# A change to a kernel

A Trainium2 kernel in raw Bass. Each change is traced through the code before it is run; then its result is given, and at the end why.

## The inputs

From the reference program:

~~~python
kernel_name = 'mk_decoder_preln_d2_seqx_r8_2ca469'
~~~

The reference program's inputs, by name, type and shape:

~~~text
x: float32 [8, 256, 256]
ctx_2048: float32 [8, 64, 256]
mask_BxSx4224_bf0: bool [8, 256, 528]
L0_attn_wq: float32 [256, 256]
L0_attn_bq: float32 [256]
L0_attn_wk: float32 [256, 256]
L0_attn_bk: float32 [256]
L0_attn_wv: float32 [256, 256]
L0_attn_bv: float32 [256]
L0_attn_wo: float32 [256, 256]
L0_attn_bo: float32 [256]
L0_xattn_wq: float32 [256, 256]
L0_xattn_wk: float32 [256, 256]
L0_xattn_wv: float32 [256, 256]
L0_xattn_wo: float32 [256, 256]
L0_ffn_router_weight: float32 [8, 256]
L0_ffn_w_in: float32 [8, 1024, 256]
L0_ffn_w_out: float32 [8, 256, 512]
L0_ffn_bias: float32 [256]
L1_attn_Wq: float32 [16, 256, 16]
L1_attn_bq: float32 [16, 16]
L1_attn_Wk: float32 [4, 256, 16]
L1_attn_bk: float32 [4, 16]
L1_attn_Wv: float32 [4, 256, 16]
L1_attn_bv: float32 [4, 16]
L1_xattn_Wq: float32 [256, 256]
L1_xattn_bq: float32 [256]
L1_xattn_Wkv: float32 [256, 512]
L1_xattn_bkv: float32 [512]
L1_xattn_Wp: float32 [256, 256]
L1_xattn_bp: float32 [256]
L1_ffn_w_router: float32 [256, 16]
L1_ffn_we1: float32 [16, 256, 128]
L1_ffn_we3: float32 [16, 256, 128]
L1_ffn_we2: float32 [16, 128, 256]
L1_ffn_ws1: float32 [256, 512]
L1_ffn_ws3: float32 [256, 512]
L1_ffn_ws2: float32 [512, 256]
~~~

## The kernel

This version passes the check below. Parts that the changes do not touch are left out, as marked.

~~~python
from contextlib import ExitStack
import numpy as np
import concourse.bass as bass
from concourse import mybir
F32 = mybir.dt.float32
BF = mybir.dt.bfloat16
I32 = mybir.dt.int32
ALU = mybir.AluOpType
ACT = mybir.ActivationFunctionType
AX = mybir.AxisListType.X
MAGIC = 12582912.0
BIG = 3.0e38
LN255 = float(np.log(255.0))
B, S, D, H, T = 8, 256, 256, 16, 16
class Signals:
# ... lines 16 to 20 left out
    def up(self, kind, *ix, by=1):
        if kind not in self.sem:
            self.sem[kind] = self.ctx.enter_context(self.nc.semaphore("s_" + kind))
        n = self.count.get(kind, 0) + by
        self.count[kind] = n
        if self.building:
            assert self.value[(kind, *ix)] == n, (kind, ix)
        else:
            assert (kind, *ix) not in self.value, (kind, ix)
            self.value[(kind, *ix)] = n
        return self.sem[kind], by
    def landing(self, kind, *ix):
        return self.up(kind, *ix, by=16)
    def at(self, kind, *ix):
        if any(type(i) is int and i < 0 for i in ix):
            return None
        if not self.building:
            return None
        return kind, self.value[(kind, *ix)]
class Queue:
    def __init__(self, e, sig, own):
        self.e, self.sig, self.seen, self.own, self.n = e, sig, {}, own, 0
    def wait_ge(self, *events):
        for ev in events:
            if ev is None:
                continue
            kind, v = ev
            if self.seen.get(kind, 0) < v:
                self.seen[kind] = v
                self.e.wait_ge(self.sig.sem[kind], v)
    def step(self):
        self.n += 1
        return self.sig.up(self.own, self.n)
    def chain(self):
        return self.sig.at(self.own, self.n) if self.n else None
class Tally:
    def same(self, *a, **k):
# ... lines 58 to 64 stand in the diff
    def __init__(self, sig):
        self.sig, self.of = sig, {}
        self.restart()
    def restart(self):
        self.until, self.turn = [[] for _ in range(8)], {}
    def take(self, ring, key, until):
        n = self.turn.get(ring, 0)
        self.turn[ring] = n + 1
        b = ring[n % len(ring)]
        before, self.until[b] = self.until[b], until
        self.of[key] = b
        return b, [self.sig.at(*k) for k in before]
def bc(ap, dim, n):
    shape = list(ap.shape)
    ix = tuple(slice(None) for _ in range(dim)) + (None,)
    return ap[ix].to_broadcast(shape[:dim] + [n] + shape[dim:])
# ... lines 81 to 93 left out
def decoder(nc, I, out):
    with ExitStack() as ctx:
        sig = Signals(nc, ctx)
        up, landing, at = sig.up, sig.landing, sig.at
        banks = Banks(sig)
        def sb(name, shape, dt=F32):
            return ctx.enter_context(nc.sbuf_tensor(name, shape, dt))
        PS = [ctx.enter_context(nc.psum_tensor(f"ps{i}", [128, 512], F32)) for i in range(8)]
        PB = [p[:, :].bitcast(BF) for p in PS]
        x = sb("x", [128, T, D])
        xnT = sb("xnT", [128, 2, T * 128])
        xn = sb("xn", [128, 2, D])
        st = sb("st", [128, T, 6])
        mv = sb("mv", [128, T, 2])
        ve = sb("ve", [128, T])
        rstd = sb("rstd", [128, T])
        half = sb("half", [128, 1])
        upb = sb("upb", [128, 128], BF)
        oneb = sb("oneb", [128, 128], BF)
        slotc = sb("slotc", [128, 1])
# ... lines 114 to 120 stand in the diff
        ctxNw = sb("ctxN", [128, 8 * D])
        ctxV, ctxQ = ctxNw[:, 0:1024].rearrange("p (c d) -> p c d", c=4), halves(ctxNw[:, 1024:2048])
        work = sb("work", [128, 9700])
        SM = sb("SM", [128, 5392])
        RS = 2048 + 128
        NROW = 16 * RS + 128
        XS = nc.dram_tensor("xs_scratch", (NROW, D), F32, kind="Internal").ap()
        YS = nc.dram_tensor("ys_scratch", (79 * 128, D), F32, kind="Internal").ap()
        small = Work(SM, 0, 5136)
        w_att = [halves(small(1536)), halves(W[:, 18464:19232])]
        b_qk = [small(4), W[:, 19232:19235]]
        b_v = [small(256), W[:, 19235:19299]]
# ... lines 133 to 135 left out
        win0, wout0 = halves(W[:, 0:16384]), W[:, 16384:24576]
        we13, we2 = halves(W[:, 0:8192]), W[:, 8192:12288]
        ws13, ws2 = halves(W[:, 12288:14336]), W[:, 14336:15360].rearrange("p (c n) -> p c n", c=4)
        w_r1 = halves(W[:, 15360:15392])
        o = 15392
        wq1, wkv, wp1 = halves(W[:, o:o + 512]), halves(W[:, o + 512:o + 1536]), halves(W[:, o + 1536:o + 2048])
        bq1, bkv, bp1 = W[:, o + 2048:o + 2304], W[:, o + 2304:o + 2816], W[:, o + 2816:o + 3072]
        zt256, sloti = SM[:, 5136:5392], work[:, 9364:9365].bitcast(I32)
        xall = [work[:, 5604:9700].rearrange("p (t n) -> p t n", t=T), W[:, 19616:23712].rearrange("p (t n) -> p t n", t=T)]
        Lg = [work[:, 5476:5604].rearrange("p (t n) -> p t n", t=T), ctxNw[:, 1608:1864].rearrange("p (t n) -> p t n", t=T)]
        kM = SM[:, 0:4096].bitcast(BF).rearrange("p (h n) -> p h n", h=H)
        Vq = ctxNw[:, 1024:1536].bitcast(BF).rearrange("p (c n) -> p c n", c=4)
        sv = ctxNw[:, 1536:1540]
        def rows_of(name):
            return I[name].rearrange("(k p) n -> p k n", p=128)
        def spread(name):
            v = I[name]
            return bass.AP(v.tensor, v.offset, [[0, 128]] + [list(p) for p in v.ap])
        def pair_mms(q, out_, pairs, start=True):
            n = len(pairs)
            for i, (l, r) in enumerate(pairs):
                mm = q.e.matmul(out_, l, r, start=start and i == 0, stop=i == n - 1, skip_group_check=True)
# ... lines 158 to 179 left out
        def ln_norm1(q, s, t, base=()):
# ... lines 181 to 183 left out
            q.wait_ge(at("rstd", s, t), at("ve", s, t), *base)
# ... lines 185 to 189 left out
        def ln_pow(q, s, p):
            for t in (2 * p, 2 * p + 1):
                ln_pow1(q, s, t)
        def ln_norm(q, s, p, base=()):
            for t in (2 * p, 2 * p + 1):
                ln_norm1(q, s, t, base)
# ... lines 196 to 224 left out
        def ends(s):
            if s == 0:
                return []
            if s == 1:
                return [at("x_a0", T - 1), at("f1t", 0, B - 1, 1), at("ps2", 0, B - 1, 3, 2), at("pv", 0, B - 1, 3),
# ... lines 230 to 234 left out
            if s == 4:
                return [at("x_a1", T - 1), at("f1t", 1, B - 1, 1), at("ps2", 1, B - 1, 3, 2), at("pv", 1, B - 1, 3)]
            return [at("x_c1", T - 1), at("c1_s", T - 1, H - 1), at("c1_ot", T - 1), at("c1_o", T - 1)]
        def y_stored(L):
            NT, NY = ((39, 2), (79, 4))[L]
# ... lines 240 to 245 left out
        class Attention:
            def __init__(self, L):
                self.L = L
                wk = Work(work, 0, 9364)
                wb, wc = (Work(W, 12288, 24576), None) if L == 0 else (Work(W, 19616, 24576), Work(W, 4096, 8192))
                self.NK = NK = 16 if L == 0 else 4
                self.per, self.KR = H // NK, 128 if L == 0 else 64
                if L == 0:
                    qk = [wb(2048) for _ in range(6)]
                    self.qw, self.kw = qk[0:3], qk[3:6]
                else:
                    self.qw, self.kw = [wb(2048), wb(2048), wc(2048)], [wb(512), wc(512), wc(512)]
                self.qs = [v.bitcast(BF).rearrange("p (h n) -> p h n", h=H) for v in self.qw]
# ... lines 259 to 264 stand in the diff
                self.rf = [aux[:, 512 * w:512 * w + 256 * m] for w, m in enumerate(self.MT)]
                self.V4 = [wk(NK * 64).rearrange("p (j h d) -> p j h d", j=2, d=32) for _ in range(2)]
                self.m = wk(32).rearrange("p (j h) -> p j h", j=2)
                self.mr = wk(32).rearrange("p (j h) -> p j h", j=2)
                self.NPw = wk(128, BF).rearrange("p (j n) -> p j n", j=2)
                self.NP = self.NPw[:, :, 0:48].rearrange("p j (c h) -> p j c h", c=3)
                self.mT = wk(128, BF)
                self.PT = [wk(512) for _ in range(6)]
                self.OT = wk(1024).rearrange("p (g n) -> p g n", g=4)
                self.rc = [wk(16) for _ in range(2)]
                self.On = [wk(256) for _ in range(2)]
                self.OnT = [halves(wk(256)) if L == 0 else None for _ in range(2)]
                self.DQ = nc.dram_tensor(f"q_parts{L}", (2, 3, 128, 512), BF, kind="Internal").ap()
                self.DK = nc.dram_tensor(f"k_parts{L}", (2, 3, self.KR, 512 if L == 0 else 256), BF, kind="Internal").ap()
                self.rp, self.rs, self.r2, self.ro = (0, 1, 6), (2, 3), (4, 5), (7,)
                self.ln = 0 if L == 0 else 3
                self.base = lambda: ends(0 if L == 0 else 3)
# ... lines 282 to 284 left out
            def kinds(self, g, kind):
                return ([4 * g + 2 * kind, 4 * g + 2 * kind + 1], 256, 0) if kind < 2 else ([4 * g + i for i in range(4)], 128, 1)
            def pt(self, b, g, kind):
                return self.PT[(12 * b + 3 * g + kind) % 6]
# ... lines 289 to 291 left out
            def next_ln(self, i):
                return (self.ln, i + 3) if i + 3 < B else (self.ln + 1, i + 2 - B) if B - 2 <= i < B else None
# ... lines 294 to 310 left out
            def pe_scores(self, q, b, u):
                L, qs, ks, NA = self.L, self.qs[b % 3], self.ks[b % 3], self.NA
                j, h0, n, w = self.group(u)
                bk, free = banks.take(self.rs, ("s1", L, b, u), [("mx", L, b, u)])
                q.wait_ge(at("stack", L, b, 5), at("rows", L, 2), at("consts", "all"), *free)
                for i in range(n):
                    h = h0 + i
                    q.e.matmul(PS[bk][:, w * i:w * i + w], qs[0:NA, h, 128 * j:128 * j + 128], ks[0:NA, h // self.per, 0:w],
                               start=i == 0, stop=False, skip_group_check=True)
                ov = PS[bk][:, :].rearrange("p (i n) -> p i n", i=n)
                q.e.matmul(ov[:, :, w - 128:w], idb[:, :], bc(maskQ[:, :], 1, n), start=False, stop=True,
                           skip_group_check=True).then_inc(*up("s1", L, b, u))
            def pe_fold(self, q, b):
                L = self.L
                bk, free = banks.take(self.rp, ("fold", L, b), [("mT", L, b)])
                q.wait_ge(at("NP", L, b), *free)
                for j in range(2):
# ... lines 328 to 343 stand in the diff
                    bk, free = banks.take(self.ro, ("pv", L, b, g // 2), [("OT", L, b, g + 1)])
                    q.wait_ge(*free)
# ... lines 346 to 355 stand in the diff
                mm.then_inc(*up("pv", L, b, g))
            def pe_fin1(self, q, b, j):
                L = self.L
                bk, free = banks.take(self.rp, ("f1t", L, b, j), [("On", L, b, j)])
                q.wait_ge(at("OT", L, b, 3), *free)
                for g in range(4):
                    mm = q.e.transpose(PS[bk][:, 128 * g:128 * g + 128], self.OT[:, g, 128 * j:128 * j + 128], idf[:, :])
# ... lines 363 to 373 left out
            def tensor(self, q):
# ... lines 375 to 377 left out
                for i in range(-2, B + 1):
# ... lines 379 to 400 left out
                    for u in range(12):
# ... lines 402 to 411 left out
                        if u == 7 and self.next_ln(i):
                            ln_turn(q, *self.next_ln(i), rp)
# ... lines 414 to 430 left out
            def dve_v(self, q, b):
                L, n = self.L, 16 * self.NK
                q.wait_ge(at("vv", L, b), at("ones", L), at("pv", L, b - 2, 3), *self.w_in())
                ps = PS[banks.of["vv", L, b]][:, 0:2 * n].rearrange("p (j h d) -> p j h d", j=2, d=16)
                q.e.tensor_tensor(self.V4[b % 2][:, :, :, 0:16], ps, bc(heads(b_v[L], 16), 1, 2), ALU.add).then_inc(*up("V", L, b))
            def dve_max(self, q, b, u):
                L = self.L
                j, h0, n, w = self.group(u)
                q.wait_ge(at("s1", L, b, u), *self.base())
                ov = PS[banks.of["s1", L, b, u]][:, :].rearrange("p (i n) -> p i n", i=n)
                q.e.tensor_reduce(self.m[:, j, h0:h0 + n], ov, AX, ALU.max).then_inc(*up("mx", L, b, u))
# ... lines 442 to 451 left out
            def dve_fin1(self, q, b, j):
                L, e = self.L, q.e
                ov = heads(PS[banks.of["f1t", L, b, j]][:, :], 32)
                q.wait_ge(at("f1t", L, b, j), *self.base())
                e.reciprocal(self.rc[j], ov[:, :, 16]).then_inc(*q.step())
                q.wait_ge(q.chain(), at("f2t", b - 1, j) if L == 0 else at("x_a1", 2 * b - 2 + j))
                e.tensor_tensor(heads(self.On[j], 16), ov[:, :, 0:16], bc(self.rc[j], 2, 16), ALU.mult).then_inc(*up("On", L, b, j))
# ... lines 459 to 462 left out
            def vector(self, q):
# ... lines 464 to 470 left out
                q.wait_ge(*self.base())
                e.memset(self.NPw, 0.0).then_inc(*q.step())
                for i in range(-2, B + 1):
# ... lines 474 to 496 left out
                    for u in range(12):
                        if n and u < 8:
                            self.dve_max(q, i + 1, u + 4)
                        if u == 2 and self.next_ln(i):
                            s, p = self.next_ln(i)
# ... lines 502 to 505 left out
                        if u == 5 and self.next_ln(i):
                            ln_norm(q, *self.next_ln(i))
# ... lines 508 to 513 left out
            def act_hi(self, q, b, w):
                L, P = self.L, self.MP[w]
                q.wait_ge(at("qk", L, b, w), at("wr", L, b - 1, 1), *self.w_in(), *self.base())
# ... lines 517 to 526 left out
            def act_mT(self, q, b):
                L = self.L
                q.wait_ge(at("fold", L, b), at("mrow", L, b - 1, 2), *self.base())
                q.e.copy(self.mT[0:48, :], PB[banks.of["fold", L, b]][0:48, 0:256]).then_inc(*up("mT", L, b))
            def act_exp(self, q, b, g, kind):
                L, n = self.L, 4 * b + g - 2
                q.wait_ge(at("ps2", L, b, g, kind), at("pv", L, n // 4, n % 4), *self.base())
                q.e.activation(self.pt(b, g, kind), PS[banks.of["ps2", L, b, g, kind]][:, :], ACT.Exp, scale=0.25).then_inc(
                    *up("exp", L, b, g, kind))
            def act_out(self, q, b, g):
                L = self.L
                q.wait_ge(at("pv", L, b, g), at("f1t", L, b - 1, 1), *self.base())
# ... lines 539 to 543 left out
            def scalar(self, q):
# ... lines 545 to 547 left out
                for i in range(-2, B + 1):
# ... lines 549 to 557 left out
                    for u in range(12):
                        if b:
                            self.act_exp(q, i, u // 3, u % 3)
                        if f and L == 0 and u in (2, 3):
                            self.act_fin2(q, i - 1, u - 2)
                        if b and u == 9:
                            self.act_out(q, i, 1)
                        if u == 8 and self.next_ln(i):
                            ln_copy(q, *self.next_ln(i))
                        self.beside(i, u, kv)
# ... lines 568 to 573 stand in the diff
                    q.wait_ge(at("On", 1, b, j), at("x_e", 0, t, 1), at("xn", 3, t))
                    q.e.tensor_tensor(x[:, t, :], x[:, t, :], self.On[j], ALU.add).then_inc(*up("x_a1", t))
            def pool_fin2(self, q, b, j):
                t = 2 * b + j
                q.wait_ge(*x_ready(0, t), at("w_o0", "b"), at("xn", 0, t))
                q.e.tensor_tensor(x[:, t, :], x[:, t, :], b_o0, ALU.add).then_inc(*up("xa0", t))
            def gpsimd(self, q):
# ... lines 581 to 584 left out
                ln_pow(q, self.ln, 0)
# ... lines 586 to 588 left out
                q.wait_ge(*self.base())
# ... lines 590 to 592 left out
                for i in range(2):
                    for j in range(2):
                        e.memset(self.V4[i][:, j, :, 16:17], 1.0).then_inc(*(up("ones", L) if (i, j) == (1, 1) else q.step()))
                kv = [kv_pool(q)] if L == 1 else []
                for i in range(-2, B + 1):
                    if i >= 1:
                        for j in range(2):
                            (self.pool_fin1 if L == 1 else self.pool_fin2)(q, i - 1, j)
                    if self.next_ln(i):
                        s, p = self.next_ln(i)
# ... lines 603 to 610 stand in the diff
                    if self.L == 0:
                        q.e.dma_start(self.qw[i][96:102, :], I["c_rows"][0:6, :]).then_inc(*landing("rows", 0, 2 * i - 6))
# ... lines 613 to 618 stand in the diff
                q.wait_ge(at("stack", L, b - 2, 5))
                for c, made in enumerate(("hi", "mid", "lo")):
                    q.wait_ge(at(made, L, b, 0), at(made, L, b, 1))
                    q.e.dma_start(DQ[c], self.part[0][c]).then_inc(*landing("wr", L, b, c - 4))
                    q.e.dma_start(DK[c], self.part[1][c][0:self.MP[1], :]).then_inc(*landing("wr", L, b, c - 1))
                def rows(D, c, n):
                    size = D.shape[1] * D.shape[2]
                    return bass.AP(D.tensor, D[c].offset, [[size // 16, 16 * n], [1, size // 16]])
                q.wait_ge(at("wr", L, b, 1), at("stack", L, b - 1, 5), at("ps2", L, b - 3, 3, 2))
                for k, (slot, c) in enumerate(((0, 0), (1, 0), (2, 0), (3, 1), (4, 1), (5, 2))):
                    q.e.dma_start(ks[16 * slot:16 * slot + 16, :, :], rows(DK, c, 1)).then_inc(*landing("stack", L, b, k - 9))
                for k, (slot, n) in enumerate(((0, 3), (3, 2), (5, 1))):
                    q.e.dma_start(qs[16 * slot:16 * slot + 16 * n, :, :], rows(DQ, 0, n)).then_inc(*landing("stack", L, b, 3 + k))
            def sp_max(self, q, b):
                L, qs, NA = self.L, self.qs[b % 3], self.NA
                q.wait_ge(at("mT", L, b))
                for c in range(3):
                    q.e.dma_start(qs[NA + c:NA + c + 1, :, :], self.mT[16 * c:16 * c + 16, :]).then_inc(*landing("mrow", L, b, c))
            def sync(self, q, beside):
# ... lines 638 to 643 stand in the diff
                    if i + 1 < B:
                        if i + 1 >= 0:
                            self.sp_max(q, i + 1)
        def mix_tensor(q, ring):
            wq, wk, wv, wo = [w_xa[:, :, 256 * i:256 * i + 256] for i in range(4)]
            for _ in range(9):
                yield
            for name, l, r in (("kq", wk, wq), ("vo", wv, wo)):
# ... lines 652 to 656 left out
                for _ in range(4):
                    yield
            for mt in range(2):
# ... lines 660 to 662 left out
                for _ in range(4):
                    yield
            for c in range(2):
# ... lines 666 to 671 left out
                for _ in range(4):
                    yield
        def mix_scalar(q):
            to = {"kq": w_kq, "vo": w_vo, 0: ctxQ[:, 0, :], 1: ctxQ[:, 1, :], 2: ctxV[:, 0:2, :], 3: ctxV[:, 2:4, :]}
            for _ in range(9):
                yield
            for name, dst in to.items():
# ... lines 679 to 681 left out
                for _ in range(4):
                    yield
        class Cross0:
            def __init__(self):
                wk = Work(work, 0, 9700)
                self.KK = [halves(wk(640)) for _ in range(2)]
                self.V = [halves(wk(512)) for _ in range(2)]
                self.Pm = [[wk(384) for _ in range(2)] for _ in range(2)]
# ... lines 690 to 816 left out
            def gpsimd(self, q):
                self.pool_front(q, 0)
                for b in range(B):
                    if b:
                        ln_pow(q, 2, b - 1)
                    if b + 2 < B:
                        ln_pow(q, 1, b + 2)
# ... lines 824 to 828 left out
        class Experts:
            def __init__(self, L):
                self.L = L
                self.NE, self.K, self.NT, self.NC = (8, 2, 39, 4) if L == 0 else (16, 4, 79, 1)
                NE, K, NT = self.NE, self.K, self.NT
                self.HD = HD = 128 * self.NC
# ... lines 835 to 840 left out
                self.selb = wr(T * NE // 2, BF).rearrange("p (t e) -> p t e", e=NE)
                self.cb = wr((T + 1) * NE // 2, BF).rearrange("p (t e) -> p t e", e=NE)
# ... lines 843 to 851 left out
                self.ce, self.cf, self.endt, self.shift = [wk(NE) for _ in range(4)]
                self.col, self.offrow = wk(2), wk(256)[0:1, :].bitcast(I32)
                self.tails = wk(NE)[0:1, :].bitcast(I32)
                self.offs, self.rows = self.offrow[:, 0:128], self.offrow[:, 128:256]
                self.XB = [wk(256) for _ in range(self.NX)]
                self.XT = [halves(wk(256)) for _ in range(2)]
# ... lines 858 to 862 left out
                self.Ub = [wk(HD) for _ in range(2)]
                self.UT = [wk(HD) for _ in range(2)]
                self.YB = [wk(256) for _ in range(self.NY)]
                if L == 1:
                    self.sU = [wk(512) for _ in range(4)]
                    self.sS = [wk(512) for _ in range(2)]
# ... lines 869 to 874 left out
                self.base = lambda: ends(2 if L == 0 else 5)
                self.w_in = lambda: [at("w_m0", "d")] if L == 0 else [at("w_m1", "1")]
            def pe_slots(self, q):
                L, NT, NC, HD = self.L, self.NT, self.NC, self.HD
                regs = {}
                for i in range(NT + 3):
# ... lines 881 to 887 left out
                    if 1 <= i <= NT:
# ... lines 889 to 898 left out
                        for c in range(n):
                            for k in range(2):
                                mm = q.e.matmul(PS[bks[c]][:, 0:N], self.XT[s % 2][:, k, :],
                                                w[:, k, bass.ds(regs[s] + 512 * c if c else regs[s], N)],
                                                start=k == 0, stop=k == 1, skip_group_check=True)
                        mm.then_inc(*up("up", L, s))
                    if 2 <= i <= NT + 1:
# ... lines 906 to 908 left out
                        for c in range(NC):
                            mm = q.e.transpose(PS[bk][:, 128 * c:128 * c + 128], self.Ub[s % 2][:, 128 * c:128 * c + 128], idf[:, :])
                        mm.then_inc(*up("u_t", L, s))
                    if i >= 3:
# ... lines 913 to 916 left out
                        for c in range(NC):
                            mm = q.e.matmul(PS[bk][:, 0:256], self.UT[s % 2][:, 128 * c:128 * c + 128],
                                            w[:, bass.ds(regs[s] + 256 * c if c else regs[s], 256)],
                                            start=c == 0, stop=c == NC - 1, skip_group_check=True)
# ... lines 921 to 923 left out
            def pe_rank(self, q, p, ring):
# ... lines 925 to 927 left out
                q.e.matmul(PS[b][:, 0:2 * NE], upb[:, :], self.selb[:, 2 * p:2 * p + 2, :].rearrange("p t e -> p (t e)"),
                           start=True, stop=False, skip_group_check=True)
                q.e.matmul(PS[b][:, 0:2 * NE], oneb[:, :], self.cb[:, 2 * p:2 * p + 2, :].rearrange("p t e -> p (t e)"),
                           start=False, stop=True, skip_group_check=True).then_inc(*up("rank", L, p))
# ... lines 932 to 997 left out
            def dve_rank_b(self, q, p):
# ... lines 999 to 1001 left out
                e.tensor_tensor(Ia[:, ts, :], PS[banks.of["rank", L, p]][:, 0:2 * self.NE].rearrange("p (t e) -> p t e", t=2),
                                bc(self.base1, 1, 2), ALU.add).then_inc(*up("rank_d", L, p))
# ... lines 1004 to 1013 left out
            def dve_route(self, q):
# ... lines 1015 to 1020 left out
                ln_norm(q, self.ln, B - 1, self.base())
# ... lines 1022 to 1024 left out
                q.wait_ge(at("tot", L), *self.base())
# ... lines 1026 to 1052 left out
            def dve_gates(self, q):
# ... lines 1054 to 1068 left out
                e.scalar_tensor_tensor(out=G, in0=G, scalar=1.0 if L == 0 else 0.8, in1=bc(self.s1[:, 1, :], 2, NE),
# ... lines 1070 to 1082 left out
                e.tensor_tensor(Ib, Ia, bc(self.shift, 1, T), ALU.add).then_inc(*q.step())
# ... lines 1084 to 1094 left out
            def dve_slots(self, q):
                L, NT, HD = self.L, self.NT, self.HD
                gates = [self.dve_gates(q)]
                for i in range(1, NT + 3):
# ... lines 1099 to 1104 left out
                    if 2 <= i <= NT + 1:
                        s = i - 2
                        q.wait_ge(at("u_t", L, s), at("down", L, s - 2), *self.base())
# ... lines 1108 to 1110 left out
            def y_copy(self, q, s, by, copy):
                L, i = self.L, s % self.NY
                if self.y_by(s) == by:
                    q.wait_ge(at("down", L, s), at(f"st{i}", L, s - self.NY), *self.base())
                    copy(self.YB[i], PS[banks.of["down", L, s]][:, 0:256]).then_inc(*up(by, L, s))
            def dve_shared(self, q, blk):
                for c in range(4):
                    q.wait_ge(at("sh_s", blk, c), at("sh_b", blk, c), at("sh_o", 4 * blk - 1), *self.base())
# ... lines 1119 to 1147 left out
            def scalar(self, q):
                L, NT, HD = self.L, self.NT, self.HD
# ... lines 1150 to 1153 left out
                for i in range(NT + 3):
# ... lines 1155 to 1157 left out
                    if i < NT:
                        s = i
                        q.wait_ge(at("x_t", L, s), at("up", L, s - 2), *self.base())
                        q.e.copy(self.XT[s % 2], halves(PS[banks.of["x_t", L, s]][:, 0:256])).then_inc(*up("xT", L, s))
                    if 1 <= i <= NT:
                        s = i - 1
                        q.wait_ge(at("up", L, s), at("u_t", L, s - 2), *self.base())
# ... lines 1165 to 1170 left out
            def act_shared(self, q, blk):
                for c in range(4):
                    q.wait_ge(at("sh_a", blk, c), at("sh_m", blk, c - 2) if c > 1 else at("sh_m", blk - 1, c + 2), *self.base())
                    q.e.activation(self.sS[c % 2], PS[banks.of["sh_a", blk, c]][:, :], ACT.Silu).then_inc(*up("sh_s", blk, c))
                    yield
            def pool_scatter(self, q, p):
                L, K = self.L, self.K
                for t in (2 * p, 2 * p + 1):
                    for j in range(K):
                        q.wait_ge(at("idx", L, p), at("xn", self.ln, t))
                        q.e.indirect_dma_start(XS, bass.IndirectOffsetOnAxis(ap=self.idx[:, t, j:j + 1], axis=0),
                                               xall[L][:, t, :], None).then_inc(*landing("sc", L, t, j))
                        yield
            def gpsimd(self, q):
                L, K = self.L, self.K
                ln_pow(q, self.ln, B - 1)
                steps([self.pool_scatter(q, B - 1)], 99)
                if L == 0:
                    q.wait_ge(*self.base())
# ... lines 1190 to 1196 left out
            def fetch(self, q, t):
# ... lines 1198 to 1200 left out
                for j in range(K):
                    q.e.indirect_dma_start(self.YG[(K * t + j) % len(self.YG)], None, YS[0:128 * self.NT, :],
                                           bass.IndirectOffsetOnAxis(ap=self.idy[:, t, j:j + 1], axis=0)).then_inc(*landing(f"g{t % 4}", L, t, j))
            def sync(self, q):
                L, NT, NX, NY = self.L, self.NT, self.NX, self.NY
                def load(s):
                    q.wait_ge(at("sc", L, T - 1, self.K - 1), at("zt", L, self.NE - 1), at("offs", L))
                    row = q.e.value_load(self.rows[0:1, s:s + 1], min_val=0, max_val=self.row_max)
                    q.wait_ge(at("x_t", L, s - NX), *self.base())
                    q.e.dma_start(self.XB[s % NX], XS[bass.ds(row, 128), :]).then_inc(*landing(f"ld{s % NX}", L, s))
                q.wait_ge(at("tails", L), at("zt", 0, 7) if L else at("dummy", 1))
                for i in range(self.NE):
                    row = q.e.value_load(self.tails[0:1, i:i + 1], min_val=0, max_val=self.NE * RS - 128)
                    q.e.dma_start(XS[bass.ds(row, 128), :], zt256).then_inc(*landing("zt", L, i))
                for i in range(NX - 1):
                    load(i)
                for i in range(NT + 3):
                    if i + NX - 1 < NT:
                        load(i + NX - 1)
                    if i >= 3:
                        s = i - 3
                        q.wait_ge(at(self.y_by(s), L, s))
                        q.e.dma_start(YS[128 * s:128 * s + 128, :], self.YB[s % NY]).then_inc(*landing(f"st{s % NY}", L, s))
        kvw = Work(W, 0, 12288)
        kv_f, kv_am, kv_s, kv_r = kvw(512), kvw(16), kvw(16), kvw(16)
        K3 = kvw(512, BF).rearrange("p (h c) -> p h c", c=64)
        vT, vq = halves(kvw(1024)), halves(kvw(512, BF))
        def kv_base():
            return ends(3)
        def kv_tensor(q, ring):
            for c in range(4):
# ... lines 1232 to 1240 left out
                for _ in range(12):
# ... lines 1242 to 1244 left out
                for g in range(8):
                    mm = q.e.transpose(PB[bk][:, 128 * g:128 * g + 128], K3[:, 2 * g:2 * g + 2, :].rearrange("p h c -> p (h c)"), idb[:, :])
                mm.then_inc(*up("kv_k", c))
                yield
            for _ in range(6):
# ... lines 1250 to 1252 left out
            for c in range(4):
                for m in range(2):
                    mm = q.e.transpose(PB[bk][:, 256 * c + 128 * m:256 * c + 128 * m + 128], vq[:, m, 128 * c:128 * c + 128], idb[:, :])
            mm.then_inc(*up("kv_q"))
        def kv_vector(q):
# ... lines 1258 to 1260 left out
            for c in range(4):
# ... lines 1262 to 1273 left out
                for _ in range(9):
# ... lines 1275 to 1302 left out
        def kv_pool(q):
# ... lines 1304 to 1306 left out
            for c in range(4):
                for _ in range(5):
                    yield
                q.wait_ge(at("kv_r", c))
                e.tensor_tensor(k3, k3, bc(kv_r, 2, 16), ALU.mult).then_inc(*q.step())
# ... lines 1312 to 1319 left out
                e.tensor_tensor(k3, k3, bc(kv_s, 2, 16), ALU.mult).then_inc(*q.step())
# ... lines 1321 to 1334 left out
        def kv_scalar(q):
            for c in range(4):
# ... lines 1337 to 1339 left out
                for _ in range(13):
                    yield
        class Cross1:
            def __init__(self):
                wk = Work(work, 0, 8460)
                self.am, self.qf = wk(16), wk(256)
                self.Q3 = wk(512, BF).rearrange("p (h c) -> p h c", c=64)
                self.q3T = [wk(512, BF).rearrange("p (g n) -> p g n", g=8) for _ in range(2)]
                self.sq, self.nsq = [wk(16) for _ in range(2)], [wk(16) for _ in range(2)]
                self.rq, self.s4, self.mm, self.nb = wk(16), wk(16), wk(16), wk(16)
                self.se, self.rs = [wk(16) for _ in range(2)], wk(16)
                self.ee = [wk(1024) for _ in range(3)]
                self.ei = [wk(512, BF) for _ in range(2)]
                self.aT = [wk(512, BF) for _ in range(3)]
                self.On, self.OnT = wk(256), halves(wk(256))
                self.r1, self.r2, self.r3, self.bO = (0, 1), (2, 3, 4, 5), (6,), (7,)
                self.N = H * T
                self.rounds = [divmod(i, H) for i in range(H * (T + 3))]
            def unit(self, n):
                return divmod(n, H) if n >= 0 else (-1, -1)
# ... lines 1360 to 1369 left out
            def pe_qt(self, q, t):
                bk, free = banks.take(self.r1, ("c1_qt", t), [("c1_q3", t)])
                q.wait_ge(at("c1_Q3", t), *free)
                for g in range(8):
                    mm = q.e.transpose(PB[bk][:, 128 * g:128 * g + 128], self.Q3[:, 2 * g:2 * g + 2, :].rearrange("p h c -> p (h c)"), idb[:, :])
# ... lines 1375 to 1379 left out
            def pe_turn(self, q, n):
                bk, free = banks.take(self.r3, ("c1_at", n), [("c1_aT", n)])
                q.wait_ge(at("c1_ei", n), *free)
                for c in range(8):
                    mm = q.e.transpose(PB[bk][:, 128 * c:128 * c + 128], self.ei[n % 2][:, 128 * c:128 * c + 128], idb[:, :])
                mm.then_inc(*up("c1_at", n))
            def pe_pv(self, q, t, hp):
                n = 8 * t + hp
                if hp == 0:
                    _, free = banks.take(self.bO, ("c1_pv", t), [("c1_On", t)])
                    q.wait_ge(*free)
                q.wait_ge(at("c1_aT", n), at("kv_Vq"))
                for h in (2 * hp, 2 * hp + 1):
                    for c in range(4):
                        mm = q.e.matmul(PS[7][:, 16 * h:16 * h + 16], self.aT[n % 3][:, 512 * (h % 2) + 128 * c:512 * (h % 2) + 128 * c + 128],
                                        Vq[:, c, 16 * h:16 * h + 16], start=h == 0 and c == 0, stop=c == 3, skip_group_check=True)
# ... lines 1396 to 1436 left out
            def dve_queries(self, q, t):
# ... lines 1438 to 1448 left out
                q.wait_ge(q.chain(), at("c1_exp", t - 2, H - 1))
                e.tensor_scalar(self.sq[t % 2], s4, 0.25, None, ALU.mult).then_inc(*q.step())
# ... lines 1451 to 1454 left out
                e.tensor_tensor(q3, q3, bc(rq, 2, 16), ALU.mult).then_inc(*q.step())
# ... lines 1456 to 1464 left out
            def dve_on(self, q, t):
                q.wait_ge(at("c1_rs", t), at("c1_pv", 8 * t + 7), at("c1_ot", t - 1))
                q.e.tensor_tensor(heads(self.On, 16), heads(PS[7][:, 0:256], 16), bc(self.rs, 2, 16), ALU.mult).then_inc(*up("c1_On", t))
            def vector(self, q):
# ... lines 1469 to 1477 left out
                for i, (t, h) in enumerate(self.rounds):
# ... lines 1479 to 1488 left out
                    if h == 8 and 1 <= t < T + 1:
                        q.wait_ge(at("c1_exp", t - 1, H - 1))
# ... lines 1491 to 1509 left out
            def act_q3T(self, q, t):
                q.wait_ge(at("c1_qt", t), at("c1_s", t - 2, H - 1), *ends(4))
                q.e.copy(self.q3T[t % 2], PB[banks.of["c1_qt", t]].rearrange("p (g n) -> p g n", g=8)).then_inc(*up("c1_q3", t))
            def act_exp(self, q, t, h):
                n = H * t + h
                q.wait_ge(at("c1_nb", t, h), at("c1_ei", n // 2 - 3), at("c1_rs", t - 2))
                q.e.activation(self.ee[n // 2 % 3][:, 512 * (h % 2):512 * (h % 2) + 512], PS[banks.of["c1_s", t, h]][:, :], ACT.Exp, bias=self.nb[:, h:h + 1],
                               scale=self.sq[t % 2][:, h:h + 1], accum_out=self.se[t % 2][:, h:h + 1]).then_inc(*up("c1_exp", t, h))
# ... lines 1518 to 1535 left out
            def pool_Q3(self, q, t):
                q.wait_ge(at("c1_qr", t), at("c1_z"), at("c1_qt", t - 1))
                q.e.tensor_scalar(self.Q3[:, :, 0:48].rearrange("p h (c d) -> p h c d", d=16), bc(heads(self.qf, 16), 2, 3), 127.0, -127.0,
# ... lines 1539 to 1570 left out
            attention[1].tensor(q)
            cross1.tensor(q)
            experts[1].tensor(q)
        def vector_program(q):
            e = q.e
            e.memset(half[:, :], -0.5).then_inc(*up("consts", "half"))
            q.wait_ge(at("c", "sq"))
# ... lines 1578 to 1585 stand in the diff
            e.tensor_copy(slotc[:, :], sloti).then_inc(*up("consts", "all"))
            attention[0].vector(q)
            cross0.vector(q)
            experts[0].vector(q)
            attention[1].vector(q)
            cross1.vector(q)
            experts[1].vector(q)
# ... lines 1593 to 1599 left out
        def gpsimd_program(q):
            q.e.iota(sloti, pattern=[[0, 1]], base=0, channel_multiplier=1).then_inc(*up("iota"))
            attention[0].gpsimd(q)
            cross0.gpsimd(q)
            experts[0].gpsimd(q)
            attention[1].gpsimd(q)
            cross1.gpsimd(q)
            experts[1].gpsimd(q)
        def sync_program(q):
            e = q.e
            xd, od = I["x"].rearrange("(t p) d -> p t d", p=128), out.rearrange("(t p) d -> p t d", p=128)
# ... lines 1611 to 1617 stand in the diff
            attention[0].sp_rows(q)
            e.dma_start(x[:, 2:8, :], xd[:, 2:8, :]).then_inc(*landing("x1", 0))
            q.wait_ge(at("consts", "all"))
            win_d, c0 = rows_of("w_in0"), 2048
            win = [late(win0[:, k, c:c + c0], win_d[:, k, c:c + c0], "w_m0", k, c) for k, n in ((0, 8192), (1, 4096)) for c in range(0, n, c0)]
            attention[0].sync(q, [
                [late(x[:, 8:16, :], xd[:, 8:16, :], "x2", 0)],
# ... lines 1625 to 1631 left out
            e.dma_start(win0[:, 1, 4096:8192], win_d[:, 1, 4096:8192]).then_inc(*landing("w_m0", "c"))
            e.dma_start(wout0.rearrange("p (c n) -> p c n", c=32), I["w_out0"].rearrange("(c p) n -> p c n", p=128)).then_inc(*landing("w_m0", "d"))
            experts[0].sync(q)
            q.wait_ge(at("down", 0, 38))
            e.dma_start(w_att[1], rows_of("w_att1")).then_inc(*landing("w_at1", "w"))
            e.dma_start(b_qk[1], I["b_qk1"]).then_inc(*landing("w_at1", "qk"))
            e.dma_start(b_v[1], spread("b_v1")).then_inc(*landing("w_at1", "b"))
            attention[1].sp_rows(q)
            e.dma_start(wq1, rows_of("w_q1")).then_inc(*landing("w_cr1", "q"))
            e.dma_start(wkv, rows_of("w_kv1")).then_inc(*landing("w_cr1", "kv"))
            e.dma_start(wp1, rows_of("w_p1")).then_inc(*landing("w_cr1", "p"))
            e.dma_start(bq1, spread("b_q1")).then_inc(*landing("w_cr1", "bq"))
            e.dma_start(bkv, spread("b_kv1")).then_inc(*landing("w_cr1", "bkv"))
            e.dma_start(bp1, spread("b_p1")).then_inc(*landing("w_cr1", "bp"))
            attention[1].sync(q, [[], [],
                [late(ws13, rows_of("ws13"), "w_m1", "s")],
                [late(ws2, I["ws2"].rearrange("(c p) n -> p c n", p=128), "w_m1", "t")],
                [late(w_r1, rows_of("w_r1"), "w_m1r", "r")],
                [late(we2.rearrange("p (c n) -> p c n", c=16), I["we2"].rearrange("(c p) n -> p c n", p=128), "w_m1", "2")]])
            q.wait_ge(*ends(4), at("kv_Vq"), at("kv_q"), at("kv_kM", 3, 1))
            e.dma_start(we13, rows_of("we13")).then_inc(*landing("w_m1", "1"))
            experts[1].sync(q)
            for t in range(T):
                q.wait_ge(at("x_e", 1, t, 3))
                e.dma_start(od[:, t, :], x[:, t, :]).then_inc(*landing("out", t))
# ... lines 1657 to 1662 left out
        ln_before.clear()
        with nc.Block() as block:
            block.tensor(lambda e: tensor_program(Queue(e, sig, "pe")))
            block.vector(lambda e: vector_program(Queue(e, sig, "dve")))
            block.scalar(lambda e: scalar_program(Queue(e, sig, "act")))
            block.gpsimd(lambda e: gpsimd_program(Queue(e, sig, "pool")))
# ... lines 1669 to 1679 stand in the diff
            b = r.view(np.uint32)
            b = ((b + 0x7FFF + ((b >> 16) & 1)) & 0xFFFF0000).astype(np.uint32).view(np.float32)
            out.append(b)
            r = (r - b).astype(np.float32)
        return out
# ... lines 1685 to 1696 stand in the diff
    c = np.ascontiguousarray
    cat = np.concatenate
    a = {k: np.asarray(v) for k, v in inp.items()}
    m = {"x": c(a["x"].reshape(2048, 256))}
    order = np.arange(256).reshape(8, 2, 16).transpose(1, 2, 0).reshape(256)
    order1 = np.arange(64).reshape(4, 16).T.reshape(64)
    m["w_att0"] = cat([a["L0_attn_wq"][:, order], a["L0_attn_wk"][:, order], a["L0_attn_wv"]], 1)
    m["b_qk0"] = c(cat([a["L0_attn_bq"][order], a["L0_attn_bk"][order]]).reshape(4, 128).T)
# ... lines 1705 to 1708 left out
    m["ctxT"] = c(ctx.reshape(512, 256).T)
    m["w_in0"] = c(a["L0_ffn_w_in"].transpose(2, 0, 1).reshape(256, 8192))
    m["w_out0"] = c(a["L0_ffn_w_out"].transpose(0, 2, 1).reshape(4096, 256))
    m["w_r0"] = c(a["L0_ffn_router_weight"].T)
    m["b_m0"] = a["L0_ffn_bias"]
    flat = lambda w: w.transpose(1, 0, 2).reshape(256, -1)
    m["w_att1"] = cat([flat(a["L1_attn_Wq"])[:, order], flat(a["L1_attn_Wk"])[:, order1], flat(a["L1_attn_Wv"])], 1)
    m["b_qk1"] = c(cat([a["L1_attn_bq"].reshape(-1)[order], a["L1_attn_bk"].reshape(-1)[order1], np.zeros(64, np.float32)]).reshape(3, 128).T)
    m["b_v1"] = a["L1_attn_bv"].reshape(-1)
# ... lines 1718 to 1720 left out
    m["we2"] = a["L1_ffn_we2"].reshape(2048, 256)
# ... lines 1722 to 1726 left out
def kernel(**inputs):
# ... lines 1728 to 1731 left out
    I = {k: nc.dram_tensor(f"in_{k}", v.shape, mybir.dt.from_np(v.dtype), kind="ExternalInput").ap()
         for k, v in arrays.items()}
    out = nc.dram_tensor("out_0", _OUT[0], F32, kind="ExternalOutput").ap()
    decoder(nc, I, out)
    r = _run(nc, [{f"in_{k}": v for k, v in arrays.items()}], core_ids=[0])
    return r.results[0]["out_0"].reshape(8, 256, 256)
~~~

## The check

Each version is built for the chip and then run in the instruction-level simulator with its race detector on. The run must end, and the outputs must be finite and agree with the reference within bounds. A version can fail by a data race, a semaphore race, a deadlock, NaN or inf, wrong values, a read of memory that it has not written, or a refusal by the build. The simulator fills memory that was never written with NaN and refuses most reads of bytes that still belong to an earlier tile. The race detector takes semaphore waits and drains, with what follows from them, as order. Queue order serves between TensorE's matmuls and transposes, except in the row-tile case below; on another engine it does not order a compute instruction's write after an earlier compute instruction's read, whatever the distance. It also counts as data races, when nothing orders them, two engines on one PSUM bank and 32-partition quadrant, reads included; two matmuls from different row tiles of one tiling mode into one bank and quadrant; and two Pool instructions in which different Q7 cores both read or both write the same 16 partitions, the cores being counted from each operand's start partition. A wait on an engine's compute instruction covers its earlier compute instructions. Most reads of SBUF or PSUM bytes last written under another tensor's name are refused, padding included.

## Change 1, to the kernel above

~~~diff
--- before.py
+++ after.py
@@ -58,7 +58,7 @@
         return self
     matmul = transpose = tensor_copy = tensor_tensor = tensor_scalar = tensor_reduce = reciprocal = same
     scalar_tensor_tensor = bn_stats = bn_aggr = memset = max = match_replace = copy = activation = same
-    iota = dma_start = indirect_dma_start = then_inc = wait_ge = same
+    iota = affine_select = dma_start = indirect_dma_start = then_inc = wait_ge = same
     def value_load(self, *a, **k):
         return 0
 class Banks:
@@ -114,7 +114,6 @@
         idf = sb("idf", [128, 128])
         idb = sb("idb", [128, 128], BF)
         maskQ = sb("maskQ", [128, 128], BF)
-        maskK = sb("maskK", [128, 128], BF)
         aux = sb("aux", [128, 1024])
         W = sb("W", [128, 24576])
         ctxT = sb("ctxT", [128, 2, 512])
@@ -259,6 +258,7 @@
                 self.ks = [v.bitcast(BF).rearrange("p (h n) -> p h n", h=NK) for v in self.kw]
                 self.NA = 102 if L == 0 else 96
                 self.NB = self.NA + 3
+                self.NC = self.NB + 15
                 self.MT = [2, 2 if L == 0 else 1]
                 self.MP = [128, 128 if L == 0 else 64]
                 self.part = [[wk(128 * m, BF) for _ in range(3)] for m in self.MT]
@@ -328,16 +328,14 @@
                     mm = q.e.transpose(PB[bk][:, 128 * j:128 * j + 128], self.NPw[:, j, :], idb[:, :])
                 mm.then_inc(*up("fold", L, b))
             def pe_attend_s(self, q, b, g, kind):
-                L, qs, ks, NB = self.L, self.qs[b % 3], self.ks[b % 3], self.NB
+                L, qs, ks, NC = self.L, self.qs[b % 3], self.ks[b % 3], self.NC
                 bk, free = banks.take(self.r2, ("ps2", L, b, g, kind), [("exp", L, b, g, kind)])
                 hs, w, kt = self.kinds(g, kind)
-                q.wait_ge(at("mrow", L, b, 2), *free)
+                q.wait_ge(at("mrow", L, b, 2), at("blocks", L, 2, 1), *free)
                 for i, h in enumerate(hs):
-                    q.e.matmul(PS[bk][:, w * i:w * i + w], ks[0:NB, h // self.per, 128 * kt:128 * kt + 128], qs[0:NB, h, 256 - w:256],
-                               start=i == 0, stop=False, skip_group_check=True)
-                ov = PS[bk][:, :].rearrange("p (i n) -> p i n", i=len(hs))
-                q.e.matmul(ov[:, :, 0:128], idb[:, :], bc(maskK[:, :], 1, len(hs)), start=False, stop=True,
-                           skip_group_check=True).then_inc(*up("ps2", L, b, g, kind))
+                    mm = q.e.matmul(PS[bk][:, w * i:w * i + w], ks[0:NC, h // self.per, 128 * kt:128 * kt + 128], qs[0:NC, h, 256 - w:256],
+                                    start=i == 0, stop=i == len(hs) - 1, skip_group_check=True)
+                mm.then_inc(*up("ps2", L, b, g, kind))
             def pe_attend_v(self, q, b, g):
                 L, V = self.L, self.V4[b % 2]
                 if g % 2 == 0:
@@ -346,10 +344,10 @@
                 bo, o0 = banks.of["pv", L, b, g // 2], 256 * (g % 2)
                 q.wait_ge(at("V", L, b))
                 for i in range(4):
-                    q.wait_ge(at("exp", L, b, g, i // 2))
+                    q.wait_ge(at("keep", L, b, g, i // 2))
                     q.e.matmul(PS[bo][32 * i:32 * i + 32, o0:o0 + 256], V[:, 0, (4 * g + i) // self.per, :],
                                self.pt(b, g, i // 2)[:, 256 * (i % 2):256 * (i % 2) + 256], start=True, stop=False, skip_group_check=True)
-                q.wait_ge(at("exp", L, b, g, 2))
+                q.wait_ge(at("keep", L, b, g, 2))
                 for i in range(4):
                     mm = q.e.matmul(PS[bo][32 * i:32 * i + 32, o0 + 128:o0 + 256], V[:, 1, (4 * g + i) // self.per, :],
                                     self.pt(b, g, 2)[:, 128 * i:128 * i + 128], start=False, stop=True, skip_group_check=True)
@@ -568,6 +566,12 @@
                     if n:
                         self.act_mT(q, i + 1)
                 steps(kv, 999)
+            def pool_keep(self, q, b, g, kind):
+                hs, w, _ = self.kinds(g, kind)
+                v = self.pt(b, g, kind).rearrange("p (i n) -> p i n", n=w)[:, :, 0:128]
+                q.wait_ge(at("exp", self.L, b, g, kind))
+                q.e.affine_select(out=v, in_=v, pattern=[[0, len(hs)], [1, 128]], compare_op=ALU.is_ge, fill=0.0, base=0,
+                                  channel_multiplier=-1).then_inc(*up("keep", self.L, b, g, kind))
             def pool_fin1(self, q, b, j):
                 if self.L == 1:
                     t = 2 * b + j
@@ -603,8 +607,11 @@
                         if s == 3 and p + 1 < B:
                             experts[0].fetch(q, 2 * p + 2)
                             experts[0].fetch(q, 2 * p + 3)
-                        ln_pow(q, s, p)
                     for u in range(12):
+                        if u == 3 and self.next_ln(i):
+                            ln_pow(q, *self.next_ln(i))
+                        if 0 <= i < B:
+                            self.pool_keep(q, i, u // 3, u % 3)
                         self.beside(i, u, kv)
             def sp_rows(self, q):
                 for i in range(3):
@@ -613,6 +620,10 @@
                         q.e.dma_start(self.kw[i][96:105, :], I["c_rows"][6:15, :]).then_inc(*landing("rows", 0, i))
                     else:
                         q.e.dma_start(self.kw[i][96:99, :], I["c_rows"][12:15, 0:512]).then_inc(*landing("rows", 1, i))
+            def sp_blocks(self, q, i):
+                NB, NC, n = self.NB, self.NC, 2048 if self.L == 0 else 512
+                q.e.dma_start(self.qw[i][NB:NC, :], I["c_rows"][15:30, :]).then_inc(*landing("blocks", self.L, i, 0))
+                q.e.dma_start(self.kw[i][NB:NC, :], I["c_rows"][30:45, 0:n]).then_inc(*landing("blocks", self.L, i, 1))
             def sp_stack(self, q, b):
                 L, r, qs, ks = self.L, b % 2, self.qs[b % 3], self.ks[b % 3]
                 DQ, DK = self.DQ[r], self.DK[r]
@@ -638,6 +649,9 @@
                 for i in range(-2, B):
                     if i + 2 < B:
                         self.sp_stack(q, i + 2)
+                    if i == -2:
+                        for n in range(3):
+                            self.sp_blocks(q, n)
                     if beside:
                         for load in beside.pop(0):
                             load()
@@ -1578,8 +1592,7 @@
             e.tensor_copy(idf[:, :], W[:, 0:128]).then_inc(*q.step())
             e.tensor_copy(idb[:, :], W[:, 0:128]).then_inc(*q.step())
             e.tensor_copy(maskQ[:, :], W[:, 128:256]).then_inc(*q.step())
-            e.tensor_copy(maskK[:, :], W[:, 256:384]).then_inc(*q.step())
-            e.tensor_copy(upb[:, :], W[:, 384:512]).then_inc(*q.step())
+            e.tensor_copy(upb[:, :], W[:, 256:384]).then_inc(*q.step())
             e.memset(oneb[:, :], 1.0).then_inc(*q.step())
             e.memset(zt256, 0.0).then_inc(*up("consts", "z256"))
             q.wait_ge(at("iota"))
@@ -1611,7 +1624,7 @@
             def late(dst, src, *name):
                 return lambda: e.dma_start(dst, src).then_inc(*landing(*name))
             e.dma_start(x[:, 0:2, :], xd[:, 0:2, :]).then_inc(*landing("x", 0))
-            e.dma_start(W[:, 0:512], I["c_sq"]).then_inc(*landing("c", "sq"))
+            e.dma_start(W[:, 0:384], I["c_sq"]).then_inc(*landing("c", "sq"))
             e.dma_start(w_att[0], rows_of("w_att0")).then_inc(*landing("w_att", 0))
             e.dma_start(b_qk[0], I["b_qk0"]).then_inc(*landing("w_att", "qk"))
             e.dma_start(b_v[0], spread("b_v0")).then_inc(*landing("w_att", "b"))
@@ -1669,11 +1682,10 @@
             block.sync(lambda e: sync_program(Queue(e, sig, "sp")))
 def constants():
     i = np.arange(128)
-    sq = np.zeros((128, 512), np.float32)
-    sq[:, 384:512] = np.where(i[:, None] < i[None, :], 1.0, 0.0)
+    sq = np.zeros((128, 384), np.float32)
+    sq[:, 256:384] = np.where(i[:, None] < i[None, :], 1.0, 0.0)
     sq[:, 0:128] = np.eye(128)
     sq[:, 128:256] = np.where(i[None, :] > i[:, None], -1e30, 0.0)
-    sq[:, 256:384] = np.where(i[:, None] > i[None, :], -1e30, 0.0)
     def part(v):
         out, r = [], v.astype(np.float32)
         for _ in range(3):
@@ -1685,12 +1697,15 @@
     start = 2.0 ** (-8.0 / H)
     slopes = np.array([start * start ** h for h in range(H)], np.float32) * np.float32(4)
     pos = np.arange(S, dtype=np.float32)
-    rows = np.ones((15, H, S), np.float32)
+    rows = np.ones((45, H, S), np.float32)
     rows[3:6] = pos
     for c in range(3):
         rows[6 + c] = part(slopes[:, None] * pos[None, :])[c]
         rows[9 + c] = -part(slopes)[c][:, None]
-    bits = (rows.reshape(15, H * S // 2, 2).view(np.uint32) >> 16).astype(np.uint32)
+    blocks, own = np.arange(1, 16)[:, None, None], (np.arange(S) // 16)[None, None, :]
+    rows[15:30] = np.where(own < blocks, -2.0 ** 99, 0.0)
+    rows[30:45] = np.where(own == blocks, 1.0, 0.0)
+    bits = (rows.reshape(45, H * S // 2, 2).view(np.uint32) >> 16).astype(np.uint32)
     return {"c_sq": sq, "c_rows": (bits[:, :, 0] | (bits[:, :, 1] << 16)).view(np.float32)}
 _OUT = ((2048, 256), "float32")
 def layout(inp):
~~~

### Trace

1. The diff, hunk by hunk.
- `Tally` gains `affine_select`.
- `maskK` is dropped.
- `self.NC = self.NB + 15` is added.
- `pe_attend_s` contracts over 0:NC, waits on `blocks` and loses its mask matmul. The last head's matmul now raises `ps2`.
- `pe_attend_v` waits on `keep` instead of `exp`.
- `pool_keep` edits PT in place on Pool.
- Pool's `ln_pow` moves from before the u loop to u == 3.
- `sp_blocks` adds six DMAs per layer, issued at i == -2 after `sp_stack(0)`.
- The constants shrink to 384 columns, `upb` moves to 256:384, and `c_rows` grows from 15 to 45 rows.

2. Sizes. For L = 0, NA = 102, NB = 105 and NC = 120. For L = 1 they are 96, 99 and 114. All stay within 128 partitions. `qw[i][NB:NC, :]` is 15 x 2048 words, and `c_rows[15:30, :]` is 15 x (16·256/2 = 2048). `kw` is 2048 or 512 words wide, and n is 2048 or 512; 512 words are 4 heads of 256 bf16, which matches NK = 4. The shapes agree.

3. Do the new rows collide with other rows? In L = 0, `stack` fills 0:96, `rows` fills q 96:102 and k 96:105, and `mrow` fills q 102:105. `blocks` takes 105:120. In L = 1, `stack` takes 0:96, k rows 96:99 come from `rows`, q rows 96:99 from `mrow`, and `blocks` takes 99:114. They are disjoint, and every row in 0:NC has a writer. `sp_stack` and `sp_max` never rewrite the block rows, so one load per buffer serves all b.

4. Mask arithmetic. Query row j holds -2^99 where q//16 < j, and key row j holds 1 where k//16 == j. Their sum is -2^99 exactly when q's block precedes k's block. For q = 0, k = 16 it is -2^99; for q = 17, k = 16 it is 0; for key block 0 all rows are 0. A power of two survives the 16-bit truncation. After scale 0.25 the exponential is zero.

5. Can the unmasked part overflow? Keys at most 15 ahead remain. The largest slope is 4·2^-0.5, times 0.25 gives 0.707, and 15 steps give about 10.6 in the exponent, far below fp32's limit near 88. Without blocks, 127 steps would give about 90. L = 1 has no slope rows. Content scores divided by four add only a modest amount for ordinary inputs. The exponential stays finite.

6. The select. `ks` is stationary, so the partition is the key and the free axis is the query. The value is `-p + n`, kept when it is at least 0, hence k <= q. Kinds 0 and 1 have w = 256, kt = 0, and the first 128 columns are queries 0..127 against keys 0..127. Kind 2 has w = 128, kt = 1 and queries 128..255 against keys 128..255. Both are diagonal squares. The view is [128,2,128] or [128,4,128], and the pattern is `[[0, len(hs)], [1, 128]]`. The zeros enter before PV, so V's ones column sums only kept terms. Pool touches SBUF only.

7. PSUM flags. The first head has `start=True`, and the others write different columns of the same bank with `start=False`. The Trainium skill's PSUM page says `first_mm` clears the bank's bits and a later matmul overwrites where the bit is clear. Each column is written once, so nothing needs the removed matmul. It also completes last among them, since matmuls complete in program order.

8. Does the PT chain hold? ACT writes the slot (12b+3g+kind)%6, Pool waits on that `exp`, and PE waits on that `keep`. Columns 128:256 of kinds 0 and 1 come from ACT alone, but `keep` follows `exp`, so order carries through. Slot reuse two groups later waits on `pv` of n = 4b+g-2, which followed its three keeps. At b = 0, g = 0, n is -2 and no wait is needed; at b = 1, g = 0 it is pv(0,2), with slots 0..2 on both sides. Closed in both directions.

9. The `blocks` semaphore. Six DMAs per layer share it: `at("blocks", L, 2, 1)` is 96 for L = 0 and 192 for L = 1. Intermediate counts would be ambiguous, but the full total needs all increments, which meets the DMA page's warning about two DMAs sharing a semaphore. L = 1 increments start after SP's wait on `down` 0,38, long after the L = 0 wait.

10. Old data in W. For L = 0 the buffers start at 12288, and early `win0` pieces end there (8192+4096). Later loads need attention's end, whose `ps2` 0,B-1,3,2 follows `blocks`. For L = 1, SP has waited `down` 0,38, after which no `win0` or `wout0` read remains, and `sp_stack(0)` waited on ACT's `hi`, itself after `base()`. Buffers 1 and 2 are touched earlier than their stacks. What lives beside attention is `kvw`, ending near word 2608 against 4096, weights below 19299, and the combine buffers, fetched to the end of layer norm 3 and so already required to be disjoint. No overlap appears.

11. Does Pool's new queue close a cycle? At iteration i it performs fin for i-1, then keeps 0,1,2, `ln_pow`, and keep 3 onward. DVE reaches `ln_norm` at u == 5 and needs `rstd`, hence exp(i,0,2). That needs ps2(i,0,2), whose `mrow` came from iteration i-1. PE's scores near u = 2 need only early DVE maxima, for example s1(i+1,6) after mx(i+1,4) at DVE u = 0. DVE's layer-norm statistics at u == 2 precede Pool's u == 3. At i = -2 and -1 no keep is issued; at i = 7 next_ln still holds; at i = 8 neither runs.

12. In L = 1, `pool_fin1` waits on `On` for i-1 before keep(i,0,0). If PE placed pv(i,0) before the f1t of i-1, that would lock. PE's placement and `kv_pool`'s skew against DVE are in omitted lines, so this stays unresolved. ACT's fin2 at u 2 and 3 suggests f1t comes early.

13. Constants. The DMA writes `W[:, 0:384]`, the copies read 0:128, 128:256 and 256:384, and `upb`'s triangle is at 256:384. The Tally pass accepts the new call. No printed use of `maskK` survives.

14. Every printed dependency closes. The riskiest new access is Pool's in-place write of PT, closed by `q.wait_ge(at("exp", self.L, b, g, kind))` and PE's `keep` waits. The leftover risk is a queue cycle in unseen placement. The forecast is a pass.

Verdict before the run: it passes the check (chance of passing: 80 in 100).

### Result

The version passed the check. It also gave the right result on a Trainium2 chip.

## Why change 1 passed

A near version produced NaN or inf:

~~~text
NonfiniteError: dt.float32@ps4_set:[[512, 128], [1, 512]]_acted has 4 nonfinite elements, 0.006103515625%
~~~

From that version to this one:

~~~diff
--- before.py
+++ after.py
@@ -259,4 +259,5 @@
                 self.NA = 102 if L == 0 else 96
                 self.NB = self.NA + 3
+                self.NC = self.NB + 15
                 self.MT = [2, 2 if L == 0 else 1]
                 self.MP = [128, 128 if L == 0 else 64]
@@ -328,10 +329,10 @@
                 mm.then_inc(*up("fold", L, b))
             def pe_attend_s(self, q, b, g, kind):
-                L, qs, ks, NB = self.L, self.qs[b % 3], self.ks[b % 3], self.NB
+                L, qs, ks, NC = self.L, self.qs[b % 3], self.ks[b % 3], self.NC
                 bk, free = banks.take(self.r2, ("ps2", L, b, g, kind), [("exp", L, b, g, kind)])
                 hs, w, kt = self.kinds(g, kind)
-                q.wait_ge(at("mrow", L, b, 2), *free)
+                q.wait_ge(at("mrow", L, b, 2), at("blocks", L, 2, 1), *free)
                 for i, h in enumerate(hs):
-                    mm = q.e.matmul(PS[bk][:, w * i:w * i + w], ks[0:NB, h // self.per, 128 * kt:128 * kt + 128], qs[0:NB, h, 256 - w:256],
+                    mm = q.e.matmul(PS[bk][:, w * i:w * i + w], ks[0:NC, h // self.per, 128 * kt:128 * kt + 128], qs[0:NC, h, 256 - w:256],
                                     start=i == 0, stop=i == len(hs) - 1, skip_group_check=True)
                 mm.then_inc(*up("ps2", L, b, g, kind))
@@ -620,4 +621,8 @@
                     else:
                         q.e.dma_start(self.kw[i][96:99, :], I["c_rows"][12:15, 0:512]).then_inc(*landing("rows", 1, i))
+            def sp_blocks(self, q, i):
+                NB, NC, n = self.NB, self.NC, 2048 if self.L == 0 else 512
+                q.e.dma_start(self.qw[i][NB:NC, :], I["c_rows"][15:30, :]).then_inc(*landing("blocks", self.L, i, 0))
+                q.e.dma_start(self.kw[i][NB:NC, :], I["c_rows"][30:45, 0:n]).then_inc(*landing("blocks", self.L, i, 1))
             def sp_stack(self, q, b):
                 L, r, qs, ks = self.L, b % 2, self.qs[b % 3], self.ks[b % 3]
@@ -645,4 +650,7 @@
                     if i + 2 < B:
                         self.sp_stack(q, i + 2)
+                    if i == -2:
+                        for n in range(3):
+                            self.sp_blocks(q, n)
                     if beside:
                         for load in beside.pop(0):
@@ -1690,10 +1698,13 @@
     slopes = np.array([start * start ** h for h in range(H)], np.float32) * np.float32(4)
     pos = np.arange(S, dtype=np.float32)
-    rows = np.ones((15, H, S), np.float32)
+    rows = np.ones((45, H, S), np.float32)
     rows[3:6] = pos
     for c in range(3):
         rows[6 + c] = part(slopes[:, None] * pos[None, :])[c]
         rows[9 + c] = -part(slopes)[c][:, None]
-    bits = (rows.reshape(15, H * S // 2, 2).view(np.uint32) >> 16).astype(np.uint32)
+    blocks, own = np.arange(1, 16)[:, None, None], (np.arange(S) // 16)[None, None, :]
+    rows[15:30] = np.where(own < blocks, -2.0 ** 99, 0.0)
+    rows[30:45] = np.where(own == blocks, 1.0, 0.0)
+    bits = (rows.reshape(45, H * S // 2, 2).view(np.uint32) >> 16).astype(np.uint32)
     return {"c_sq": sq, "c_rows": (bits[:, :, 0] | (bits[:, :, 1] << 16)).view(np.float32)}
 _OUT = ((2048, 256), "float32")
~~~

The riskiest spot is the exponential of scores that are masked only afterwards. With `maskK` gone, `pool_keep` zeroes future keys after ACT's `Exp`, so the raw exponential must stay finite. The position rows give slope·(k − q), positive for a future key. For head 0, 4·2^-0.5·0.25 ≈ 0.707, so 127 steps ahead give about 89.8, above fp32's exponential limit near 88.7, with content added.

The near version contracts only to `NB`. Its message names `ps4`, one of `self.r2 = (4, 5)`, in its acted form: 4 of 128·512 = 65536 elements, which is 0.0061%. Likely these are the farthest future pairs of the steepest head; the message names neither head nor group.

Here `ks[0:NC, ...]` and `qs[0:NC, ...]` include `np.where(own < blocks, -2.0 ** 99, 0.0)` against `np.where(own == blocks, 1.0, 0.0)`. Every pair whose key lies in a later block of 16 gets -2^99 and exponentiates to zero. At most 15 steps remain, about 10.6, and `affine_select` removes them. `at("blocks", L, 2, 1)` makes PE wait until all rows have landed.

The deciding rule is fp32 overflow in code arithmetic: a mask after `Exp` cannot protect `Exp`.

The trace in hindsight. Step 5 decided it: it computed 10.6 with blocks and about 90 without, the very overflow of the near version, and step 4 showed which pairs the block rows suppress. Step 5's "Content scores divided by four add only a modest amount" is a guess about the inputs; the pass supports it for those inputs. Step 6 took the sign and sense of `affine_select` from its arguments; the right result settles that. Step 10 relied partly on unprinted combine buffers and on the omitted body of `Work`. Steps 11 and 12 rested on left-out PE and `kv_pool` placement; the pass settles step 12's doubt about a queue cycle, and no hang exists.

To carry over. When a causal mask moves from before the exponential to after it, compute the largest unmasked exponent, position bias included, and check that what still enters the scores keeps it below fp32's limit.
